# A change to a kernel

A Trainium2 kernel in raw Bass. Each change is traced through the code before it is run; then its result is given, and at the end why.

## The inputs

From the reference program:

~~~python
kernel_name = 'mk_gnn_preln_d2_gnn_r64_512ac5'
~~~

The reference program's inputs, by name, type and shape:

~~~text
x: float32 [100000, 128]
src: int32 [25000]
dst: int32 [25000]
edge_attr_128: float32 [25000, 128]
L0_gnn_msg_W1: float32 [384, 128]
L0_gnn_msg_b1: float32 [128]
L0_gnn_msg_W2: float32 [128, 128]
L0_gnn_msg_b2: float32 [128]
L0_gnn_upd_W1: float32 [256, 128]
L0_gnn_upd_b1: float32 [128]
L0_gnn_upd_W2: float32 [128, 128]
L0_gnn_upd_b2: float32 [128]
L0_gnn_ln_gamma: float32 [128]
L0_gnn_ln_beta: float32 [128]
L1_gnn_u: float32 [64, 128]
L1_gnn_W1a: float32 [256, 256]
L1_gnn_b1a: float32 [256]
L1_gnn_W1b: float32 [256, 128]
L1_gnn_b1b: float32 [128]
L1_gnn_W2a: float32 [384, 256]
L1_gnn_b2a: float32 [256]
L1_gnn_W2b: float32 [256, 128]
L1_gnn_b2b: float32 [128]
~~~

## The kernel

This version passes the check below. Parts that the changes do not touch are left out, as marked.

~~~python
from contextlib import ExitStack
import concourse.bass as bass
from concourse import mybir
F32 = mybir.dt.float32
BF16 = mybir.dt.bfloat16
I32 = mybir.dt.int32
ALU = mybir.AluOpType
ACT = mybir.ActivationFunctionType
P = 128
TILES = 4
GROUP = TILES * P
LN_EPS = 1e-5
NO_ROW = 1 << 20
class At:
    def __init__(self, turn, slot, per):
        self.turn, self.slot, self.per = turn, slot, per
    @staticmethod
    def number(i, per):
        return At(i // per, i % per, per)
    def __add__(self, lag):
        return At(self.turn + (self.slot + lag) // self.per, (self.slot + lag) % self.per, self.per)
    @property
    def index(self):
        return self.turn * self.per + self.slot
    @property
    def done(self):
        return self.turn * self.per + (self.slot + 1)
    def ring(self, n):
        return self.slot % n
    def uses(self, n, each=1):
        return self.turn * (self.per // n * each) + (self.slot // n + 1) * each
    def inside(self, groups):
        return not isinstance(self.turn, int) or 0 <= self.index < groups
    def quarter(self):
        return self.slot % 4, At(self.turn, self.slot // 4, self.per // 4)
def steps(eng, body, first, end, loop_turns, per):
    a, b = loop_turns
    if b > a:
        for i in range(first, a * per):
            body(At.number(i, per))
        with eng.Fori(a, b) as turn:
            for slot in range(per):
                body(At(turn, slot, per))
    for i in range(b * per if b > a else first, end):
        body(At.number(i, per))
def ring_landed(g, n, dmas=1):
    return g.uses(n, 16 * dmas)
def build(nc, x, edge_attr_T, src_cols, dst_cols, next_cols, dst_rows, prev_rows,
          msg_W1, msg_b1, msg_W2, msg_b2, upd_W1, upd_b1, upd_W2, upd_b2, ln_gamma, ln_beta,
          glob_u, W1a, b1a, W1b, b1b, W2a, b2a, W2b, b2b, out):
    n_nodes, D = x.shape
    NG = -(-n_nodes // GROUP)
# ... lines 53 to 60 stand in the diff
    carry_d = nc.dram_tensor("carry_scratch", [3, EG + 1], F32, kind="Internal").ap()
    ctx = ExitStack()
    with ctx:
        def sb(name, shape, dt=F32):
            return ctx.enter_context(nc.sbuf_tensor(name, shape, dt))
        def sem(name):
            return ctx.enter_context(nc.semaphore(name))
        def sems(prefix, names):
            return {n: sem(f"{prefix}_{n}") for n in names.split()}
        def slot_sems(name, n):
            return [sem(f"{name}{k}") for k in range(n)]
        ident = sb("ident", [P, P])
        eps = sb("eps", [P, 1])
        gamma_b = sb("gamma_b", [P, P])
        beta_b = sb("beta_b", [P, P])
        b2b_b = sb("b2b_b", [P, P])
        msg_W1s = sb("msg_W1s", [P, 3, P])
        msg_W2s = sb("msg_W2s", [P, 1, P])
        upd_W1s = sb("upd_W1s", [P, 2, P])
        upd_W2s = sb("upd_W2s", [P, 1, P])
        W1as = sb("W1as", [P, 2, 2 * P])
        W1bs = sb("W1bs", [P, 2, P])
        W2as = sb("W2as", [P, 3, 2 * P])
        W2bs = sb("W2bs", [P, 2, P])
        cols = sb("cols", [P, 10])
        MSG_B1, MSG_B2, UPD_B1, B1A, B1B, B2A, GLOB = 0, 1, 2, 3, 5, 6, 8
        b2a_full = sb("b2a_full", [P, 2])
        ones3 = sb("ones3", [3, P], BF16)
        bias_f = sb("bias_f", [1, 2, P])
        bias_rest = sb("bias_rest", [1, 2, 2, P])
        bias_parts = sb("bias_parts", [1, 3, 2, GROUP], BF16)
        bias_rows = sb("bias_rows", [3, 2, GROUP], BF16)
        UPD_B2, B2B = 0, 1
        dstc = sb("dstc", [P, EG, TILES], I32)
# ... lines 95 to 121 stand in the diff
        b_zT, b_sum, b_agg, b_same, b_rcount = take(2), take(2), take(2), take(2), take(2)
# ... lines 123 to 128 stand in the diff
                    return [sb(f"{name}_{what}{k}", [P, 12, *shape]) for k in range(2)]
                self.stats = two("stats", 6)
                self.both, self.diff, self.sq = two("both"), two("diff"), two("sq")
# ... lines 132 to 134 left out
        bank = [ctx.enter_context(nc.psum_tensor(f"bank{k}", big, F32)) for k in range(8)]
        hT_ps, v0_ps, v1_ps, o_ps, d_ps = bank[0:5]
        a_ps = bank[5:8]
        weights_in, bias_cols_in, edge_lists_in, bias_rows_in = map(
            sem, ("weights_in", "bias_cols_in", "edge_lists_in", "bias_rows_in"))
        ident_ready, const_ready, bias_chain, glob_ready, b2a_ready, norms_clear = map(
            sem, ("ident_ready", "const_ready", "bias_chain", "glob_ready", "b2a_ready", "norms_clear"))
        L = sems("lists", "idx idx_out same count ends_out ends_in carry carry_out carry_in rcount rcount_out")
        N = sems("n", "stats link var sd norms xn hT_ps hT u_ps uT d_ps t that scaled xb x1 "
                      "x1n h1T_ps h1T v0_ps v1_ps v0T v1T o_ps out")
        n_x_in, n_x1_stored, n_out_stored = slot_sems("n_x_in", 4), slot_sems("n_x1_stored", 8), slot_sems("n_out_stored", 2)
# ... lines 146 to 160 stand in the diff
                eng.wait_ge(s, 16 * dmas * len(range(k, groups, len(slots))))
        def first_phase_done(eng):
            eng.wait_ge(N["out"], NG)
            eng.wait_ge(A["new"], EG)
# ... lines 165 to 172 stand in the diff
                    eng.lower_val(count_)
# ... lines 174 to 179 stand in the diff
            rows = t[n_nodes - GROUP:n_nodes, :] if last_group(g) else t[bass.ds(g.index * GROUP, GROUP), :]
            return rows.rearrange("(p j) f -> p (j f)", p=P)
        def edge_rows(t, g):
            return t[bass.ds(g.index * GROUP, GROUP), :].rearrange("(j p) f -> p j f", p=P)
        def tiles(t):
            return t[:, :].rearrange("p (j f) -> p j f", j=TILES)
        def tile(t, j):
            return t[:, j * P:(j + 1) * P]
        def list_row(t, g):
            return t[bass.ds(g.index, 1), :].broadcast_to([P, GROUP])
        def idx_cols(t, g):
            return t[bass.ds(g.index, 1), :, :].rearrange("o p j -> (o p) j")
# ... lines 192 to 234 stand in the diff
                    if (g + -4).inside(NG):
# ... lines 236 to 241 stand in the diff
                    r = f.ring(2)
                    if (f + -2).inside(EG):
                        sp.wait_ge(a_xs_in[r], ring_landed(f + -2, 2, TILES))
                        sp.wait_ge(a_xd_in[r], ring_landed(f + -2, 2, TILES))
                    sp.dma_start(srcidx[r][:, :], idx_cols(src_cols, f)).then_inc(a_idx_in[r], 16)
                    sp.dma_start(dstidx[r][:, :], idx_cols(dst_cols, f)).then_inc(a_idx_in[r], 16)
                f = e
                if q == 1 and f.inside(EG):
                    if (f + -1).inside(EG):
                        sp.wait_ge(A["sum"], (f + -1).done)
                    sp.dma_start(a_same[0][:, :], list_row(same_d, f)).then_inc(a_same_in[0], 16)
                f = e + -2
                if q == 2 and f.inside(EG):
                    sp.wait_ge(A["new"], f.done)
                    sp.dma_start(edge_rows(x1_edge, f), tiles(a_new[0])).then_inc(a_stored[0], 16)
                f = e + 1
                if q == 3 and f.inside(EG):
                    r = f.ring(2)
                    if (f + -2).inside(EG):
                        sp.wait_ge(A["m_ps"], (f + -2).done)
                    sp.dma_start(a_attrT[r][:, :], edge_attr_T[:, bass.ds(f.index * GROUP, GROUP)]).then_inc(a_attr_in[r], 16)
                g = i + -3
                if g.inside(NG):
                    sp.wait_ge(N["x1"], g.done)
                    if last_group(g):
                        p = g + -1
                        sp.wait_ge(n_x1_stored[p.ring(8)], ring_landed(p, 8))
                    sp.dma_start(node_rows(x1, g), n_x1[g.ring(8)][:, :]).then_inc(n_x1_stored[g.ring(8)], 16)
                g = i + -8
                if g.inside(NG):
                    sp.wait_ge(N["out"], g.done)
                    if last_group(g):
# ... lines 274 to 297 stand in the diff
                    if (g + -4).inside(EG):
                        sp.wait_ge(B["xb"], (g + -4).done)
                        sp.wait_ge(B["xdn"], (g + -4).done)
                    sp.dma_start(tiles(b_xd[r]), edge_rows(x1_edge, g)).then_inc(b_xd_in[r], 16)
                g = i + 1
                if g.inside(EG):
# ... lines 304 to 306 left out
                    sp.dma_start(b_attrT[r][:, :], edge_attr_T[:, bass.ds(g.index * GROUP, GROUP)]).then_inc(b_attr_in[r], 16)
                g = i
                if g.inside(EG):
# ... lines 310 to 312 left out
                    sp.dma_start(b_same[r][:, :], list_row(same_d, g)).then_inc(b_same_in[r], 16)
                    sp.dma_start(b_rcount[r][:, :], list_row(rcount_d, g)).then_inc(b_same_in[r], 16)
                    r = g.ring(4)
# ... lines 316 to 322 stand in the diff
        def _(pe):
            def transpose4(ps, src):
                for j in range(TILES):
                    last = pe.transpose(tile(ps, j), tile(src, j), ident[:, :])
# ... lines 327 to 341 left out
            pe.wait_ge(weights_in, 16 * N_WEIGHT_DMAS)
            pe.wait_ge(bias_cols_in, 16 * N_COL_DMAS)
# ... lines 344 to 351 left out
            def step(i):
# ... lines 353 to 414 left out
            def edge_step(i):
# ... lines 416 to 418 left out
                if g.inside(EG):
                    r = g.ring(2)
                    pe.wait_ge(B["sT"], g.done)
                    pe.wait_ge(b_attr_in[r], ring_landed(g, 2))
                    product(m_ps[0], W1as, 0, [(0, b_sT[r]), (1, b_attrT[r])])
                    product(m_ps[1], W1as, 1, [(0, b_sT[r]), (1, b_attrT[r])]).then_inc(B["m_ps"], 1)
                g = i + -1
                if g.inside(EG):
# ... lines 427 to 430 left out
                    product(u_ps[1], W2as, 1, [(0, b_dT[r]), (1, b_agg[r])]).then_inc(B["u_ps"], 1)
                g = i
                if g.inside(EG):
                    r = g.ring(2)
                    pe.wait_ge(B["mT"], g.done)
                    product(z_ps, W1bs, 0, [(0, b_mT[0][r]), (1, b_mT[1][r])]).then_inc(B["z_ps"], 1)
# ... lines 437 to 444 left out
                if g.inside(EG):
                    r = g.ring(2)
                    if (g + -1).inside(EG):
                        pe.wait_ge(B["new"], (g + -1).done)
# ... lines 449 to 455 stand in the diff
            def relu(out_, in_, bias=None):
                if bias is None:
                    return act.activation(out_[:, :], in_[:, :], ACT.Relu)
                return act.activation(out_[:, :], in_[:, :], ACT.Relu, bias=bias)
            def col(k):
                return cols[:, k:k + 1]
            def root(norms, r):
                return act.activation(norms.sd[r][:, :], norms.sumsq[r][:, :], ACT.Sqrt, bias=eps[:, :], scale=1.0 / D)
            def norm(norms, r, stream, dst, src):
                for j in range(TILES):
                    c = stream * TILES + j
# ... lines 467 to 472 stand in the diff
            def step(i):
                q, e = i.quarter()
# ... lines 475 to 481 left out
                if q == 1 and f.inside(EG):
                    act.wait_ge(A["u_ps"], f.done)
                    relu(a_uT[0], a_ps[2], col(UPD_B1)).then_inc(A["uT"], 1)
# ... lines 485 to 489 left out
                if g.inside(NG):
                    act.wait_ge(N["u_ps"], g.done)
                    relu(n_uT[g.ring(2)], v0_ps, col(UPD_B1)).then_inc(N["uT"], 1)
# ... lines 493 to 496 left out
                if g.inside(NG):
                    if (g + -2).inside(NG):
                        act.wait_ge(N["scaled"], (g + -2).done)
                    norm(node_norms, b.ring(2), 1, n_that[g.ring(2)], n_t[g.ring(2)]).then_inc(N["that"], 1)
# ... lines 501 to 539 left out
            def edge_step(i):
# ... lines 541 to 543 left out
                if g.inside(EG):
# ... lines 545 to 547 left out
                    relu(b_mT[1][r], m_ps[1], col(B1A + 1)).then_inc(B["mT"], 1)
# ... lines 549 to 555 left out
                if g.inside(EG):
# ... lines 557 to 560 left out
                    act.activation(b_zT[r][:, :], z_ps[:, :], ACT.Identity, bias=col(B1B)).then_inc(B["zT"], 1)
# ... lines 562 to 566 left out
                if g.inside(EG):
                    r = g.ring(2)
                    act.wait_ge(B["s_ps"], g.done)
                    relu(b_sT[r], ta_ps).then_inc(B["sT"], 1)
# ... lines 571 to 577 stand in the diff
            def stats(norms, r, stream, src):
                for j in range(TILES):
                    last = dve.bn_stats(norms.stats[r][:, stream * TILES + j, :], tile(src, j))
                return last
            def variances(norms, r, link, n):
                s = norms.stats[r]
                dve.tensor_tensor(norms.both[r][:, :], s[:, :, 2], s[:, :, 5], ALU.add)
                dve.tensor_tensor(norms.diff[r][:, :], s[:, :, 1], s[:, :, 4], ALU.subtract).then_inc(link, 1)
                dve.wait_ge(link, 3 * n - 2)
                dve.scalar_tensor_tensor(out=norms.mean[r][:, :], in0=norms.diff[r][:, :], scalar=-0.5, in1=s[:, :, 1],
                                         op0=ALU.mult, op1=ALU.add)
                dve.scalar_tensor_tensor(out=norms.sq[r][:, :], in0=norms.diff[r][:, :], scalar=D / 4.0,
                                         in1=norms.diff[r][:, :], op0=ALU.mult, op1=ALU.mult).then_inc(link, 1)
                dve.wait_ge(link, 3 * n - 1)
                return dve.tensor_tensor(norms.sumsq[r][:, :], norms.sq[r][:, :], norms.both[r][:, :], ALU.add)
            def invert(norms, r, link, n):
                dve.reciprocal(norms.rstd[r][:, :], norms.sd[r][:, :]).then_inc(link, 1)
# ... lines 595 to 610 left out
            dve.memset(zeros_r, 0.0).then_inc(const_ready, 1)
            dve.wait_ge(const_ready, 1)
            dve.wait_ge(bias_cols_in, 16 * N_COL_DMAS)
# ... lines 614 to 617 left out
            for k in range(3):
                for b in range(2):
                    dve.tensor_copy(wide(k)[:, b, :, :],
                                    rests[k][:, b, :].unsqueeze(1).broadcast_to([1, TILES, P])).then_inc(bias_chain, 1)
                n += 2
                dve.wait_ge(bias_chain, n)
                if k < 2:
                    dve.tensor_tensor(rests[k + 1], rests[k], wide(k)[:, :, 0, :], ALU.subtract).then_inc(bias_chain, 1)
                    n += 1
                    dve.wait_ge(bias_chain, n)
            dve.wait_ge(glob_ready, 1)
            dve.tensor_tensor(b2a_full[:, :], bank[0][:, 0:2], cols[:, B2A:B2A + 2], ALU.add).then_inc(b2a_ready, 1)
            dve.wait_ge(edge_lists_in, 64)
            dve.tensor_tensor(samec[:, :, :], dstc[:, :, :], nextc[:, :, :], ALU.is_equal).then_inc(L["idx"], 1)
            dve.wait_ge(L["idx"], 1)
# ... lines 633 to 654 stand in the diff
                if b.inside(NG + 5):
                    dve.wait_ge(N["sd"], b.done)
                    invert(node_norms, b.ring(2), N["link"], b.done).then_inc(N["norms"], 1)
                g = i + 1
                if g.inside(NG):
                    norm(node_norms, b.ring(2), 0, n_xn[g.ring(4)], n_x[g.ring(4)]).then_inc(N["xn"], 1)
# ... lines 661 to 669 left out
                if g.inside(NG):
                    dve.wait_ge(N["o_ps"], g.done)
                    if (g + -2).inside(NG):
                        dve.wait_ge(n_out_stored[g.ring(2)], ring_landed(g + -2, 2))
# ... lines 674 to 699 left out
                if g.inside(NG):
                    dve.wait_ge(N["x1"], g.done)
# ... lines 702 to 711 left out
                if q == 2 and eb.inside(EG):
                    dve.wait_ge(a_xs_in[eb.ring(2)], ring_landed(eb, 2, TILES))
                    stats(edge_norms, eb.ring(2), 0, a_xs[eb.ring(2)])
                    dve.wait_ge(a_xd_in[eb.ring(2)], ring_landed(eb, 2, TILES))
                    stats(edge_norms, eb.ring(2), 1, a_xd[eb.ring(2)]).then_inc(A["stats"], 1)
                f = e + -1
                if q == 3 and f.inside(EG):
                    dve.wait_ge(A["o_ps"], f.done)
                    dve.scalar_tensor_tensor(out=a_t[0][:, :], in0=a_xdn[f.ring(2)][:, :], scalar=0.0,
                                             in1=a_ps[2][:, :], op0=ALU.max, op1=ALU.add).then_inc(A["t"], 1)
                if q == 3 and eb.inside(EG + 2):
                    if f.inside(EG):
                        dve.wait_ge(A["t"], f.done)
                        stats(edge_norms, eb.ring(2), 2, a_t[0]).then_inc(A["t_stats"], 1)
                        dve.wait_ge(A["t_stats"], f.done)
# ... lines 727 to 733 stand in the diff
                if g.inside(EG):
                    r = g.ring(2)
                    dve.wait_ge(b_same_in[r], ring_landed(g, 2, 2))
                    dve.wait_ge(B["zT"], g.done)
                    before = 0.0
                    if (g + -1).inside(EG):
                        dve.wait_ge(B["sum"], (g + -1).done)
                        before = b_sum[1 - r][:, GROUP - 1:GROUP]
                    dve.tensor_tensor_scan(b_sum[r][:, :], b_same[r][:, :], b_zT[r][:, :], before, ALU.mult, ALU.add
                                           ).then_inc(B["sum"], 1)
                    dve.wait_ge(B["sum"], g.done)
                    dve.tensor_tensor(b_agg[r][:, :], b_sum[r][:, :], b_rcount[r][:, :], ALU.mult).then_inc(B["agg"], 1)
                g = i + 1
                if g.inside(EG):
# ... lines 748 to 750 left out
                    norm(edge_norms, r, 0, b_xsn[r], b_xs[g.ring(4)]).then_inc(B["xsn"], 1)
                    norm(edge_norms, r, 1, b_xdn[r], b_xd[g.ring(4)]).then_inc(B["xdn"], 1)
                g = i + 2
                if g.inside(EG):
                    r = g.ring(2)
                    dve.wait_ge(b_src_in[g.ring(4)], ring_landed(g, 4, TILES))
                    stats(edge_norms, r, 0, b_xs[g.ring(4)])
                    dve.wait_ge(b_xd_in[g.ring(4)], ring_landed(g, 4))
# ... lines 759 to 762 left out
                if g.inside(EG):
                    dve.wait_ge(B["o_ps"], g.done)
                    dve.wait_ge(B["xb"], g.done)
                    if (g + -4).inside(EG):
                        dve.wait_ge(b_scattered[g.ring(4)], ring_landed(g + -4, 4, TILES))
# ... lines 768 to 774 stand in the diff
            pool.memset(ident[:, :], 0.0).then_inc(ident_ready, 1)
# ... lines 776 to 784 stand in the diff
                pool.indirect_dma_start(out=tile(dst, j), out_offset=None, in_=table,
                                        in_offset=bass.IndirectOffsetOnAxis(ap=idx[:, j:j + 1], axis=0)
                                        ).then_inc(semaphore, 16)
            def scatter(table, idx, src, semaphore):
                for j in range(TILES):
                    pool.indirect_dma_start(out=table, in_=tile(src, j), in_offset=None,
                                            out_offset=bass.IndirectOffsetOnAxis(ap=idx[:, j:j + 1], axis=0),
                                            bounds_check=n_nodes - 1, oob_is_err=False).then_inc(semaphore, 16)
            def step(i):
                q, e = i.quarter()
                g = i + -2
                if g.inside(NG):
                    s = g.ring(2)
                    pool.wait_ge(N["that"], g.done)
                    over_tiles(n_scaled[s], n_that[s], gamma_b, ALU.mult).then_inc(N["scaled"], 1)
                    pool.wait_ge(N["scaled"], g.done)
# ... lines 801 to 807 stand in the diff
                if f.inside(EG):
                    first = q in (1, 3)
                    if first:
                        waits = [(a_idx_in[r], ring_landed(f, 2, 2))]
                        if (f + -2).inside(EG):
                            waits.append((A["xsn" if q == 1 else "xdn"], (f + -2).done))
                            if q == 3:
                                waits.append((A["xb"], (f + -2).done))
                        wait_all(pool, waits)
                    for j in ((0, 1) if first else (2, 3)):
# ... lines 818 to 821 left out
                if q == 2 and e.inside(EG):
                    pool.wait_ge(a_xd_in[e.ring(2)], ring_landed(e, 2, TILES))
                    if (e + -2).inside(EG):
                        pool.wait_ge(A["new"], (e + -2).done)
                    over_tiles(a_xb[e.ring(2)], a_xd[e.ring(2)], beta_b, ALU.add).then_inc(A["xb"], 1)
                f = e + -2
                if q == 1 and f.inside(EG):
# ... lines 829 to 831 left out
                    over_tiles(a_scaled[0], a_that[0], gamma_b, ALU.mult).then_inc(A["scaled"], 1)
                    pool.wait_ge(A["scaled"], f.done)
                    if (f + -1).inside(EG):
# ... lines 835 to 855 stand in the diff
                    r = g.ring(4)
                    waits = [(b_idx_in[r], ring_landed(g, 4))]
                    if (g + -4).inside(EG):
# ... lines 859 to 865 stand in the diff
                    pool.wait_ge(b_xd_in[r], ring_landed(g, 4))
                    if (g + -4).inside(EG):
                        pool.wait_ge(B["new"], (g + -4).done)
                    over_tiles(b_xb[r], b_xd[r], b2b_b, ALU.add).then_inc(B["xb"], 1)
                g = i + -3
                if g.inside(EG):
# ... lines 872 to 878 stand in the diff
    import concourse.bacc as bacc
    from concourse.bass_utils import run_bass_kernel_spmd
    a = {k: np.ascontiguousarray(v) for k, v in inputs.items()}
    n_edges = a["src"].shape[0]
    groups = -(-n_edges // GROUP)
    pad = groups * GROUP - n_edges
    def padded(v, fill):
        return np.concatenate([v, np.full((pad,) + v.shape[1:], fill, v.dtype)])
    def columns(v):
        return np.ascontiguousarray(v.reshape(groups, TILES, P).transpose(0, 2, 1))
    dst, none = a["dst"], np.full(1, -1, a["dst"].dtype)
# ... lines 890 to 908 left out
~~~

## The check

Each version is built for the chip and then run in the instruction-level simulator with its race detector on. The run must end, and the outputs must be finite and agree with the reference within bounds. A version can fail by a data race, a semaphore race, a deadlock, NaN or inf, wrong values, a read of memory that it has not written, or a refusal by the build. The simulator fills memory that was never written with NaN and refuses most reads of bytes that still belong to an earlier tile.

## Change 1, to the kernel above

~~~diff
--- before.py
+++ after.py
@@ -53,8 +53,12 @@
     EG = src_cols.shape[0]
     n_edges = EG * GROUP
     assert D == P and NG > 12 and EG >= 8
-    x1 = nc.dram_tensor("x1_scratch", [n_nodes, D], F32, kind="Internal").ap()
-    x1_edge = nc.dram_tensor("x1_edge_scratch", [n_edges, D], F32, kind="Internal").ap()
+    x1_table = nc.dram_tensor("x1_scratch", [n_nodes + n_edges, D], F32, kind="Internal").ap()
+    x1, x1_edge = x1_table[0:n_nodes, :], x1_table[n_nodes:n_nodes + n_edges, :]
+    MAP_COLS = -(-n_nodes // P)
+    row_map = nc.dram_tensor("row_map_scratch", [P * MAP_COLS, 1], I32, kind="Internal").ap()
+    edge_row_d = nc.dram_tensor("edge_row_scratch", [EG, P, TILES], I32, kind="Internal").ap()
+    src_row_d = nc.dram_tensor("src_row_scratch", [EG, P, TILES], I32, kind="Internal").ap()
     same_d = nc.dram_tensor("same_scratch", [EG, GROUP], F32, kind="Internal").ap()
     rcount_d = nc.dram_tensor("rcount_scratch", [EG, GROUP], F32, kind="Internal").ap()
     rowidx_d = nc.dram_tensor("rowidx_scratch", [EG, P, TILES], I32, kind="Internal").ap()
@@ -95,27 +99,29 @@
         nextc = sb("nextc", [P, EG, TILES], I32)
         samec = sb("samec", [P, EG, TILES])
         rowidx = sb("rowidx", [P, EG, TILES], I32)
+        edge_row = sb("edge_row", [P, EG, TILES], I32)
+        own_row = sb("own_row", [P, MAP_COLS], I32)
         ends = sb("ends", [1, 2, EG])
         carries = sb("carries", [1, EG + 1])
         carry_in = sb("carry_in", [EG, 1])
         big = [P, GROUP]
         n_taken = [0]
-        room = [sb(f"room{k}", big) for k in range(62)]
+        room = [sb(f"room{k}", big) for k in range(64)]
         def take(n):
             n_taken[0] += n
             return room[n_taken[0] - n:n_taken[0]]
-        (dstr, prevr, samer, ones_r, zeros_r, count, through, count2, count3, rcount) = [
-            room[40 + k][0:EG, :].bitcast(I32) if k < 2 else room[40 + k][0:EG, :] for k in range(10)]
+        dstr, prevr = (sb(w, [EG, GROUP], I32)[:, :] for w in ("dstr", "prevr"))
+        samer, ones_r, zeros_r, count, through, count2, count3, rcount = (
+            sb(w, [EG, GROUP])[:, :] for w in ("samer", "ones_r", "zeros_r", "count", "through", "count2", "count3", "rcount"))
         n_x, n_xn, n_x1 = take(4), take(4), take(8)
         n_out, n_x1n = take(2), take(2)
-        n_t, n_that, n_scaled, n_xb = take(2), take(2), take(2), take(2)
+        n_t, n_that, n_scaled, n_xb = take(2), take(2), take(2), take(4)
         n_hT, n_uT, n_h1T, n_v0T, n_v1T = take(2), take(2), take(2), take(2), take(2)
         a_xs, a_xd, a_xsn, a_xdn, a_xb = take(2), take(2), take(1), take(2), take(2)
         a_attrT, a_sT, a_dT = take(2), take(1), take(2)
         a_mT, a_zT, a_sum, a_uT = take(1), take(1), take(2), take(1)
         a_t, a_that, a_scaled, a_new, a_same = take(1), take(1), take(1), take(1), take(1)
         n_taken[0] = 0
-        p_rows = take(4)
         b_xs, b_xd, b_xb, b_new = take(4), take(4), take(4), take(4)
         b_xsn, b_xdn, b_attrT, b_sT, b_dT = take(2), take(2), take(2), take(2), take(2)
         b_mT, b_uT = [take(2), take(2)], [take(2), take(2)]
@@ -123,6 +129,8 @@
         srcidx = [sb(f"srcidx_{k}", [P, TILES], I32) for k in range(4)]
         dstidx = [sb(f"dstidx_{k}", [P, TILES], I32) for k in range(2)]
         outidx = [sb(f"outidx_{k}", [P, TILES], I32) for k in range(4)]
+        map_idx = [sb(f"map_idx_{k}", [P, TILES], I32) for k in range(2)]
+        map_rows = [sb(f"map_rows_{k}", [P, TILES], I32) for k in range(2)]
         class Norms:
             def __init__(self, name):
                 def two(what, *shape):
@@ -146,15 +154,19 @@
         A = sems("a", "stats t_stats link var sd norms xsn xdn s_ps d_ps sT dT m_ps mT z_ps zT sum u_ps uT o_ps xb t that scaled new")
         a_idx_in, a_xs_in, a_xd_in, a_attr_in = (slot_sems(f"a_{w}_in", 2) for w in ("idx", "xs", "xd", "attr"))
         a_same_in, a_stored = slot_sems("a_same_in", 1), slot_sems("a_stored", 1)
-        p_rows_in, p_scattered = slot_sems("p_rows_in", 4), slot_sems("p_scattered", 4)
+        map_own_ready, map_own_in = sem("map_own_ready"), sem("map_own_in")
+        map_set_in, map_set, map_get_in, map_got, map_stored = (
+            slot_sems(f"map_{w}", 2) for w in ("set_in", "set", "get_in", "got", "stored"))
         B = sems("b", "stats link var sd norms xsn xdn s_ps d_ps sT dT m_ps mT z_ps zT sum agg u_ps uT o_ps xb new")
         b_src_in, b_scattered, b_outidx_in = (slot_sems(f"b_{w}", 4) for w in ("src_in", "scattered", "outidx_in"))
         b_idx_in, b_xd_in, b_attr_in, b_same_in = (slot_sems(f"b_{w}_in", n) for w, n in (("idx", 4), ("xd", 4), ("attr", 2), ("same", 2)))
         N_WEIGHT_DMAS = 11
         N_COL_DMAS = 11
-        A_STEPS = (-8, max(NG + 9, 4 * (EG + 2)))
+        MAP_TURNS = -(-EG // 4)
+        A_STEPS = (-8, max(NG + 9, 4 * (EG + 2), 8 * MAP_TURNS + 2 * (EG + 1)))
         A_LOOP = (2, min((NG - 4) // 8, (EG - 2) // 2))
-        P_STEPS, P_LOOP = (0, EG + 1), (1, EG // 4)
+        SET_STEPS, SET_LOOP = (0, 8 * MAP_TURNS), (2, min(A_LOOP[1], (EG - 1) // 4))
+        GET_STEPS, GET_LOOP = (8 * MAP_TURNS, A_STEPS[1]), (MAP_TURNS + 1, A_LOOP[1])
         B_STEPS, B_LOOP = (-4, EG + 3), (1, (EG - 4) // 4)
         def all_landed(eng, slots, groups, dmas=1):
             for k, s in enumerate(slots):
@@ -165,8 +177,6 @@
             all_landed(eng, n_x1_stored, NG)
             all_landed(eng, n_out_stored, NG)
             all_landed(eng, a_stored, EG)
-        def patch_done(eng):
-            all_landed(eng, p_scattered, EG, TILES)
         def wait_all(eng, pairs):
             for _, count_ in pairs:
                 if not isinstance(count_, int):
@@ -174,6 +184,9 @@
             eng.wait_ge(ident_ready, 2)
             for semaphore, count_ in pairs:
                 eng.wait_ge(semaphore, count_)
+        NO_LOOP = (0, 0)
+        def map_group(i):
+            return At(i.turn, i.slot // 2, 4)
         def last_group(g):
             return isinstance(g.turn, int) and g.index == NG - 1
         def node_rows(t, g):
@@ -192,43 +205,48 @@
         block = ctx.enter_context(nc.Block())
         @block.sync
         def _(sp):
-            for col, src, k in ((MSG_B1, msg_b1, 1), (MSG_B2, msg_b2, 1), (UPD_B1, upd_b1, 1), (B1A, b1a, 2),
-                                (B1B, b1b, 1), (B2A, b2a, 2), (GLOB, glob_u[0, :], 1)):
-                for h in range(k):
-                    sp.dma_start(cols[:, col + h:col + h + 1],
-                                 src[h * P:(h + 1) * P].rearrange("(p o) -> p o", o=1)).then_inc(bias_cols_in, 16)
-            sp.dma_start(bias_f[:, UPD_B2, :], upd_b2.rearrange("(o f) -> o f", o=1)).then_inc(bias_cols_in, 16)
-            sp.dma_start(bias_f[:, B2B, :], b2b.rearrange("(o f) -> o f", o=1)).then_inc(bias_cols_in, 16)
-            for dst, src in ((gamma_b, ln_gamma), (beta_b, ln_beta), (b2b_b, b2b)):
-                sp.dma_start(dst[:, :], src.rearrange("(o f) -> o f", o=1).broadcast_to([P, P])).then_inc(weights_in, 16)
-            for dst, src in ((msg_W1s, msg_W1), (msg_W2s, msg_W2), (upd_W1s, upd_W1), (upd_W2s, upd_W2),
-                             (W1as, W1a), (W1bs, W1b), (W2as, W2a), (W2bs, W2b)):
-                sp.dma_start(dst[:, :, :], src.rearrange("(k p) n -> p k n", p=P)).then_inc(weights_in, 16)
             sp.dma_start(dstc[:, :, :], dst_cols.rearrange("g p j -> p g j")).then_inc(edge_lists_in, 16)
             sp.dma_start(nextc[:, :, :], next_cols.rearrange("g p j -> p g j")).then_inc(edge_lists_in, 16)
             sp.dma_start(dstr, dst_rows).then_inc(edge_lists_in, 16)
             sp.dma_start(prevr, prev_rows).then_inc(edge_lists_in, 16)
-            sp.wait_ge(bias_chain, 8)
-            for k in range(3):
-                sp.dma_start(bias_rows[k:k + 1, :, :], bias_parts[:, k, :, :]).then_inc(bias_rows_in, 16)
-            sp.wait_ge(L["idx"], 2)
-            sp.dma_start(rowidx_d.rearrange("g p j -> p g j"), rowidx[:, :, :]).then_inc(L["idx_out"], 16)
-            sp.wait_ge(L["same"], 1)
-            sp.dma_start(same_d, samer).then_inc(L["idx_out"], 16)
-            sp.wait_ge(L["count"], 2)
-            sp.dma_start(carry_d[0:1, 0:EG].rearrange("o g -> g o"), count[:, GROUP - 1:GROUP]).then_inc(L["ends_out"], 16)
-            sp.dma_start(carry_d[1:2, 0:EG].rearrange("o g -> g o"), through[:, GROUP - 1:GROUP]).then_inc(L["ends_out"], 16)
-            sp.wait_ge(L["ends_out"], 32)
-            sp.dma_start(ends[:, 0, :], carry_d[0:1, 0:EG]).then_inc(L["ends_in"], 16)
-            sp.dma_start(ends[:, 1, :], carry_d[1:2, 0:EG]).then_inc(L["ends_in"], 16)
-            sp.wait_ge(L["carry"], 2)
-            sp.dma_start(carry_d[2:3, :], carries[:, :]).then_inc(L["carry_out"], 16)
-            sp.wait_ge(L["carry_out"], 16)
-            sp.dma_start(carry_in[:, :], carry_d[2:3, 0:EG].rearrange("o g -> g o")).then_inc(L["carry_in"], 16)
-            sp.wait_ge(L["rcount"], 3)
-            sp.dma_start(rcount_d, rcount).then_inc(L["rcount_out"], 16)
-            sp.wait_ge(L["idx_out"], 32)
-            sp.wait_ge(L["rcount_out"], 16)
+            def bias_loads():
+                for col, src, k in ((MSG_B1, msg_b1, 1), (MSG_B2, msg_b2, 1), (UPD_B1, upd_b1, 1), (B1A, b1a, 2),
+                                    (B1B, b1b, 1), (B2A, b2a, 2), (GLOB, glob_u[0, :], 1)):
+                    for h in range(k):
+                        sp.dma_start(cols[:, col + h:col + h + 1],
+                                     src[h * P:(h + 1) * P].rearrange("(p o) -> p o", o=1)).then_inc(bias_cols_in, 16)
+                sp.dma_start(bias_f[:, UPD_B2, :], upd_b2.rearrange("(o f) -> o f", o=1)).then_inc(bias_cols_in, 16)
+                sp.dma_start(bias_f[:, B2B, :], b2b.rearrange("(o f) -> o f", o=1)).then_inc(bias_cols_in, 16)
+            def list_stores(i):
+                if i == -2:
+                    sp.wait_ge(L["idx"], 2)
+                    sp.dma_start(rowidx_d.rearrange("g p j -> p g j"), rowidx[:, :, :]).then_inc(L["idx_out"], 16)
+                    sp.wait_ge(L["same"], 1)
+                    sp.dma_start(same_d, samer).then_inc(L["idx_out"], 16)
+                    sp.wait_ge(map_own_ready, 2)
+                    sp.dma_start(row_map.rearrange("(p c) o -> p (c o)", p=P), own_row[:, :]).then_inc(map_own_in, 16)
+                    sp.dma_start(edge_row_d.rearrange("g p j -> p g j"), edge_row[:, :, :]).then_inc(L["idx_out"], 16)
+                    sp.wait_ge(bias_chain, 8)
+                    for k in range(3):
+                        sp.dma_start(bias_rows[k:k + 1, :, :], bias_parts[:, k, :, :]).then_inc(bias_rows_in, 16)
+                    sp.wait_ge(L["idx_out"], 48)
+                if i == 2:
+                    sp.wait_ge(L["count"], 2)
+                    sp.dma_start(carry_d[0:1, 0:EG].rearrange("o g -> g o"), count[:, GROUP - 1:GROUP]).then_inc(L["ends_out"], 16)
+                    sp.dma_start(carry_d[1:2, 0:EG].rearrange("o g -> g o"), through[:, GROUP - 1:GROUP]).then_inc(L["ends_out"], 16)
+                if i == 3:
+                    sp.wait_ge(L["ends_out"], 32)
+                    sp.dma_start(ends[:, 0, :], carry_d[0:1, 0:EG]).then_inc(L["ends_in"], 16)
+                    sp.dma_start(ends[:, 1, :], carry_d[1:2, 0:EG]).then_inc(L["ends_in"], 16)
+                if i == 6:
+                    sp.wait_ge(L["carry"], 2)
+                    sp.dma_start(carry_d[2:3, :], carries[:, :]).then_inc(L["carry_out"], 16)
+                if i == 7:
+                    sp.wait_ge(L["carry_out"], 16)
+                    sp.dma_start(carry_in[:, :], carry_d[2:3, 0:EG].rearrange("o g -> g o")).then_inc(L["carry_in"], 16)
+                if i == 10:
+                    sp.wait_ge(L["rcount"], 3)
+                    sp.dma_start(rcount_d, rcount).then_inc(L["rcount_out"], 16)
             def step(i):
                 g = i + 3
                 if g.inside(NG):
@@ -236,6 +254,8 @@
                         sp.wait_ge(N["xb"], (g + -4).done)
                         sp.wait_ge(N["xn"], (g + -4).done)
                     sp.dma_start(n_x[g.ring(4)][:, :], node_rows(x, g)).then_inc(n_x_in[g.ring(4)], 16)
+                if isinstance(i.turn, int):
+                    list_stores(i.index)
                 q, e = i.quarter()
                 f = e + 2
                 if q == 0 and f.inside(EG):
@@ -274,24 +294,44 @@
                         p = g + -1
                         sp.wait_ge(n_out_stored[p.ring(2)], ring_landed(p, 2))
                     sp.dma_start(node_rows(out, g), n_out[g.ring(2)][:, :]).then_inc(n_out_stored[g.ring(2)], 16)
-            steps(sp, step, *A_STEPS, A_LOOP, 8)
-            def patch_step(i):
-                g = i
-                if g.inside(EG):
-                    r = g.ring(4)
-                    if (g + -4).inside(EG):
-                        wait_all(sp, [(p_scattered[r], ring_landed(g + -4, 4, TILES))])
-                    sp.dma_start(tiles(p_rows[r]), edge_rows(x1_edge, g)).then_inc(p_rows_in[r], 16)
-                    sp.dma_start(outidx[r][:, :], idx_cols(rowidx_d, g)).then_inc(p_rows_in[r], 16)
+            def map_set_step(i):
+                step(i)
+                m = map_group(i) + 1
+                if i.slot % 2 == 0 and m.inside(EG):
+                    r = m.ring(2)
+                    if (m + -2).inside(EG):
+                        wait_all(sp, [(map_set[r], ring_landed(m + -2, 2, TILES))])
+                    sp.dma_start(map_idx[r][:, :], idx_cols(rowidx_d, m)).then_inc(map_set_in[r], 16)
+                    sp.dma_start(map_rows[r][:, :], idx_cols(edge_row_d, m)).then_inc(map_set_in[r], 16)
+            def map_get_step(i):
+                step(i)
+                m = map_group(i) + (1 - 4 * MAP_TURNS)
+                if i.slot % 2 == 0 and m.inside(EG):
+                    r = m.ring(2)
+                    if (m + -2).inside(EG):
+                        wait_all(sp, [(map_got[r], ring_landed(m + -2, 2, TILES))])
+                    sp.dma_start(map_idx[r][:, :], idx_cols(src_cols, m)).then_inc(map_get_in[r], 16)
+                m = map_group(i) + (-1 - 4 * MAP_TURNS)
+                if i.slot % 2 == 0 and m.inside(EG):
+                    r = m.ring(2)
+                    wait_all(sp, [(map_got[r], ring_landed(m, 2, TILES))])
+                    sp.dma_start(idx_cols(src_row_d, m), map_rows[r][:, :]).then_inc(map_stored[r], 16)
+            first = SET_STEPS[0] - 2
+            steps(sp, step, A_STEPS[0], first, NO_LOOP, 8)
+            bias_loads()
+            steps(sp, map_set_step, first, SET_STEPS[1], SET_LOOP, 8)
+            all_landed(sp, map_set, EG, TILES)
+            sp.dma_start(map_idx[0][:, :], idx_cols(src_cols, At.number(0, 4))).then_inc(map_get_in[0], 16)
+            steps(sp, map_get_step, *GET_STEPS, GET_LOOP, 8)
             first_phase_done(sp)
-            steps(sp, patch_step, *P_STEPS, P_LOOP, 4)
+            all_landed(sp, map_stored, EG)
             def edge_step(i):
                 g = i + 4
                 if g.inside(EG):
                     r = g.ring(4)
                     if (g + -4).inside(EG):
                         sp.wait_ge(b_src_in[r], ring_landed(g + -4, 4, TILES))
-                    sp.dma_start(srcidx[r][:, :], idx_cols(src_cols, g)).then_inc(b_idx_in[r], 16)
+                    sp.dma_start(srcidx[r][:, :], idx_cols(src_row_d, g)).then_inc(b_idx_in[r], 16)
                 g = i + 3
                 if g.inside(EG):
                     r = g.ring(4)
@@ -316,7 +356,6 @@
                     if (g + -4).inside(EG):
                         sp.wait_ge(b_scattered[r], ring_landed(g + -4, 4, TILES))
                     sp.dma_start(outidx[r][:, :], idx_cols(rowidx_d, g)).then_inc(b_outidx_in[r], 16)
-            patch_done(sp)
             steps(sp, edge_step, *B_STEPS, B_LOOP, 4)
             all_landed(sp, b_scattered, EG, TILES)
         @block.tensor
@@ -449,7 +488,6 @@
                     pe.wait_ge(B["uT"], g.done)
                     rows_product(d_ps, None, [b_uT[0][r], b_uT[1][r]], W2bs).then_inc(B["o_ps"], 1)
             first_phase_done(pe)
-            patch_done(pe)
             steps(pe, edge_step, *B_STEPS, B_LOOP, 4)
         @block.scalar
         def _(act):
@@ -467,6 +505,11 @@
                     last = act.activation(tile(dst, j), tile(src, j), ACT.Identity,
                                           bias=norms.shift[r][:, c:c + 1], scale=norms.rstd[r][:, c:c + 1])
                 return last
+            for dst, src in ((gamma_b, ln_gamma), (beta_b, ln_beta), (b2b_b, b2b)):
+                act.dma_start(dst[:, :], src.rearrange("(o f) -> o f", o=1).broadcast_to([P, P])).then_inc(weights_in, 16)
+            for dst, src in ((upd_W1s, upd_W1), (upd_W2s, upd_W2), (W2as, W2a), (W2bs, W2b),
+                             (msg_W1s, msg_W1), (msg_W2s, msg_W2), (W1as, W1a), (W1bs, W1b)):
+                act.dma_start(dst[:, :, :], src.rearrange("(k p) n -> p k n", p=P)).then_inc(weights_in, 16)
             act.wait_ge(const_ready, 1)
             act.wait_ge(bias_cols_in, 16 * N_COL_DMAS)
             act.wait_ge(b2a_ready, 1)
@@ -571,7 +614,6 @@
                     act.wait_ge(B["d_ps"], g.done)
                     relu(b_dT[r], tb_ps).then_inc(B["dT"], 1)
             first_phase_done(act)
-            patch_done(act)
             steps(act, edge_step, *B_STEPS, B_LOOP, 4)
         @block.vector
         def _(dve):
@@ -633,22 +675,24 @@
             dve.scalar_tensor_tensor(out=rowidx[:, :, :], in0=samec[:, :, :], scalar=float(NO_ROW), in1=dstc[:, :, :],
                                      op0=ALU.mult, op1=ALU.add).then_inc(L["idx"], 1)
             dve.tensor_tensor(samer, dstr, prevr, ALU.is_equal).then_inc(L["same"], 1)
-            dve.wait_ge(L["same"], 1)
-            dve.tensor_tensor_scan(count, samer, ones_r, 0.0, ALU.mult, ALU.add).then_inc(L["count"], 1)
-            dve.tensor_tensor_scan(through, samer, zeros_r, 1.0, ALU.mult, ALU.add).then_inc(L["count"], 1)
-            dve.wait_ge(L["ends_in"], 32)
-            dve.tensor_tensor_scan(carries[:, 1:EG + 1], ends[:, 1, :], ends[:, 0, :], 0.0, ALU.mult, ALU.add
-                                   ).then_inc(L["carry"], 2)
-            dve.wait_ge(L["carry_in"], 16)
-            dve.scalar_tensor_tensor(out=count2, in0=through, scalar=carry_in[:, 0:1], in1=count,
-                                     op0=ALU.mult, op1=ALU.add).then_inc(L["rcount"], 1)
-            dve.wait_ge(L["rcount"], 1)
-            dve.tensor_scalar(count3, count2, 1.0, None, ALU.max).then_inc(L["rcount"], 1)
-            dve.wait_ge(L["rcount"], 2)
-            dve.reciprocal(rcount, count3).then_inc(L["rcount"], 1)
             dve.wait_ge(norms_clear, 4)
-            dve.wait_ge(L["idx_out"], 32)
-            dve.wait_ge(L["rcount_out"], 16)
+            def edge_counts(i):
+                if i == 1:
+                    dve.wait_ge(L["same"], 1)
+                    dve.tensor_tensor_scan(count, samer, ones_r, 0.0, ALU.mult, ALU.add).then_inc(L["count"], 1)
+                    dve.tensor_tensor_scan(through, samer, zeros_r, 1.0, ALU.mult, ALU.add).then_inc(L["count"], 1)
+                if i == 5:
+                    dve.wait_ge(L["ends_in"], 32)
+                    dve.tensor_tensor_scan(carries[:, 1:EG + 1], ends[:, 1, :], ends[:, 0, :], 0.0, ALU.mult, ALU.add
+                                           ).then_inc(L["carry"], 2)
+                if i == 9:
+                    dve.wait_ge(L["carry_in"], 16)
+                    dve.scalar_tensor_tensor(out=count2, in0=through, scalar=carry_in[:, 0:1], in1=count,
+                                             op0=ALU.mult, op1=ALU.add).then_inc(L["rcount"], 1)
+                    dve.wait_ge(L["rcount"], 1)
+                    dve.tensor_scalar(count3, count2, 1.0, None, ALU.max).then_inc(L["rcount"], 1)
+                    dve.wait_ge(L["rcount"], 2)
+                    dve.reciprocal(rcount, count3).then_inc(L["rcount"], 1)
             def step(i):
                 q, e = i.quarter()
                 b = i + 1
@@ -727,7 +771,17 @@
                     if eb.inside(EG):
                         dve.wait_ge(A["stats"], eb.done)
                     variances(edge_norms, eb.ring(2), A["link"], eb.done).then_inc(A["var"], 1)
-            steps(dve, step, *A_STEPS, A_LOOP, 8)
+                g = i
+                if g.inside(NG):
+                    if (g + -4).inside(NG):
+                        dve.wait_ge(N["x1"], (g + -4).done)
+                    dve.tensor_tensor(tiles(n_xb[g.ring(4)]), tiles(n_x[g.ring(4)]), beta_b[:, :].unsqueeze(1).broadcast_to([P, TILES, P]),
+                                      ALU.add).then_inc(N["xb"], 1)
+                if isinstance(i.turn, int):
+                    edge_counts(i.index)
+            steps(dve, step, A_STEPS[0], 0, NO_LOOP, 8)
+            dve.wait_ge(weights_in, 16 * N_WEIGHT_DMAS)
+            steps(dve, step, 0, A_STEPS[1], A_LOOP, 8)
             def edge_step(i):
                 d_ps = bank[3]
                 g = i + -1
@@ -768,7 +822,6 @@
                     dve.tensor_tensor(b_new[g.ring(4)][:, :], d_ps[:, :], b_xb[g.ring(4)][:, :], ALU.add
                                       ).then_inc(B["new"], 1)
             first_phase_done(dve)
-            patch_done(dve)
             steps(dve, edge_step, *B_STEPS, B_LOOP, 4)
         @block.gpsimd
         def _(pool):
@@ -776,9 +829,9 @@
             pool.wait_ge(ident_ready, 1)
             pool.affine_select(out=ident[:, :], in_=ident[:, :], compare_op=ALU.not_equal, fill=1.0, base=0,
                                pattern=[[-1, P]], channel_multiplier=1).then_inc(ident_ready, 1)
-            pool.wait_ge(weights_in, 16 * N_WEIGHT_DMAS)
-            pool.wait_ge(L["idx_out"], 32)
-            pool.wait_ge(L["rcount_out"], 16)
+            pool.iota(own_row[:, :], pattern=[[1, MAP_COLS]], base=0, channel_multiplier=MAP_COLS).then_inc(map_own_ready, 1)
+            pool.iota(edge_row[:, :, :], pattern=[[GROUP, EG], [P, TILES]], base=n_nodes, channel_multiplier=1
+                      ).then_inc(map_own_ready, 1)
             def over_tiles(dst, src, row, op):
                 return pool.tensor_tensor(tiles(dst), tiles(src), row[:, :].unsqueeze(1).broadcast_to([P, TILES, P]), op)
             def gather(dst, table, idx, j, semaphore):
@@ -801,7 +854,8 @@
                     if (g + -8).inside(NG):
                         pool.wait_ge(N["out"], (g + -8).done)
                         pool.wait_ge(n_x1_stored[g.ring(8)], ring_landed(g + -8, 8))
-                    pool.tensor_tensor(n_x1[g.ring(8)][:, :], n_scaled[s][:, :], n_xb[s][:, :], ALU.add
+                    pool.wait_ge(N["xb"], g.done)
+                    pool.tensor_tensor(n_x1[g.ring(8)][:, :], n_scaled[s][:, :], n_xb[g.ring(4)][:, :], ALU.add
                                        ).then_inc(N["x1"], 1)
                 f = e + 2 if q else e + 1
                 r = f.ring(2)
@@ -835,21 +889,38 @@
                         pool.wait_ge(a_stored[0], ring_landed(f + -1, 1))
                     pool.tensor_tensor(a_new[0][:, :], a_scaled[0][:, :], a_xb[f.ring(2)][:, :], ALU.add
                                        ).then_inc(A["new"], 1)
-                g = i
-                if g.inside(NG):
-                    pool.wait_ge(n_x_in[g.ring(4)], ring_landed(g, 4))
-                    if (g + -2).inside(NG):
-                        pool.wait_ge(N["x1"], (g + -2).done)
-                    over_tiles(n_xb[g.ring(2)], n_x[g.ring(4)], beta_b, ALU.add).then_inc(N["xb"], 1)
-            steps(pool, step, *A_STEPS, A_LOOP, 8)
-            def patch_step(i):
-                g = i + -1
-                if g.inside(EG):
-                    r = g.ring(4)
-                    wait_all(pool, [(p_rows_in[r], ring_landed(g, 4, 2))])
-                    scatter(x1, outidx[r], p_rows[r], p_scattered[r])
+            def map_set_step(i):
+                m = map_group(i)
+                r, half = m.ring(2), i.slot % 2
+                if m.inside(EG):
+                    if half == 0:
+                        wait_all(pool, [(map_set_in[r], ring_landed(m, 2, 2))])
+                    for j in (2 * half, 2 * half + 1):
+                        pool.indirect_dma_start(out=row_map, in_=map_rows[r][:, j:j + 1], in_offset=None,
+                                                out_offset=bass.IndirectOffsetOnAxis(ap=map_idx[r][:, j:j + 1], axis=0),
+                                                bounds_check=n_nodes - 1, oob_is_err=False).then_inc(map_set[r], 16)
+                step(i)
+            def map_get_step(i):
+                m = map_group(i) + -4 * MAP_TURNS
+                r, half = m.ring(2), i.slot % 2
+                if m.inside(EG):
+                    if half == 0:
+                        waits = [(map_get_in[r], ring_landed(m, 2))]
+                        if (m + -2).inside(EG):
+                            waits.append((map_stored[r], ring_landed(m + -2, 2)))
+                        wait_all(pool, waits)
+                    for j in (2 * half, 2 * half + 1):
+                        pool.indirect_dma_start(out=map_rows[r][:, j:j + 1], out_offset=None, in_=row_map,
+                                                in_offset=bass.IndirectOffsetOnAxis(ap=map_idx[r][:, j:j + 1], axis=0)
+                                                ).then_inc(map_got[r], 16)
+                step(i)
+            steps(pool, step, A_STEPS[0], 0, NO_LOOP, 8)
+            pool.wait_ge(weights_in, 16 * N_WEIGHT_DMAS)
+            pool.wait_ge(map_own_in, 16)
+            steps(pool, map_set_step, *SET_STEPS, SET_LOOP, 8)
+            all_landed(pool, map_set, EG, TILES)
+            steps(pool, map_get_step, *GET_STEPS, GET_LOOP, 8)
             first_phase_done(pool)
-            steps(pool, patch_step, *P_STEPS, P_LOOP, 4)
             def edge_step(i):
                 g = i + 3
                 if g.inside(EG):
@@ -859,7 +930,7 @@
                         waits.append((B["xsn"], (g + -4).done))
                     wait_all(pool, waits)
                     for j in range(TILES):
-                        gather(b_xs[r], x1, srcidx[r], j, b_src_in[r])
+                        gather(b_xs[r], x1_table, srcidx[r], j, b_src_in[r])
                 g = i + 1
                 if g.inside(EG):
                     r = g.ring(4)
@@ -872,7 +943,6 @@
                     r = g.ring(4)
                     wait_all(pool, [(B["new"], g.done), (b_outidx_in[r], ring_landed(g, 4))])
                     scatter(out, outidx[r], b_new[r], b_scattered[r])
-            patch_done(pool)
             steps(pool, edge_step, *B_STEPS, B_LOOP, 4)
 def kernel(**inputs):
     import numpy as np
~~~

### Trace

1. Hunks in order.
- DRAM: `x1` and `x1_edge` become slices of `x1_table`; `row_map`, `edge_row_d` and `src_row_d` are new.
- SBUF: `edge_row`, `own_row`, `map_idx` and `map_rows` are new. `room` grows from 62 to 64, ten list tensors leave it, `n_xb` gets 4 slots and `p_rows` goes.
- Semaphores and ranges: `map_*` replace `p_*`; `SET_*`/`GET_*` are added; `patch_done` goes.
- SP: weight loads leave, bias loads move to step -2, list traffic moves into `list_stores(i)`, and map steps are wrapped around `step`. Phase B reads `src_row_d`.
- ACT issues the weight DMAs.
- DVE: counts move into `edge_counts(i)`, and it now writes `n_xb`.
- Pool: two iotas, map scatter and gather, gather from `x1_table`, start-up waits changed.

2. Room count. Phase A takes 16 + 4 + 10 + 10 = 40 for nodes, then 9 + 5 + 5 + 5 = 24 for edges, giving 64, which matches `room`. Each slot is 2048 bytes, so this is 128 KiB, plus 20 KiB for ten list tensors. Weights take about 10.5 KiB and bias tiles about 11 KiB. Visible growth stays far from the limit of about 208 KiB.

3. Row numbers. `edge_row` holds `n_nodes + 512*g + 128*j + p`; `edge_rows` stores with "(j p)", the same order, and the edge part of `x1_table` starts at `n_nodes`. `own_row` holds `p*MAP_COLS + c`, stored with "(p c)", so each entry equals its own row. Rows with `NO_ROW` added exceed `bounds_check=n_nodes - 1` and are skipped. Values agree with the old patching of `x1`.

4. Set phase. SP at i=-2 is turn -1, slot 6, so `map_group(i)+1` is 0; at i=0 it loads m=1. Pool uses m=0 at i=0 and i=1, four scatters, `map_set[0]` reaching 64. SP at i=2 wants m=2 and waits `map_set[0]` >= 64 before overwriting slot 0. In the loop the largest m is 4*b <= EG-1, so the symbolic `inside` is safe. Does the scatter meet the identity store? `pool.wait_ge(map_own_in, 16)` precedes it.

5. Get phase. `all_landed(sp, map_set, ...)` and the same on Pool precede the first gather. m=0 is loaded explicitly; at i=8*MAP_TURNS SP loads m=1. Pool m=2 waits `map_stored[0]` >= 16 for the reuse of `map_rows`. SP stores m only after `map_got`. The last m=EG-1 is stored at i=8*MAP_TURNS+2*EG, inside the new `A_STEPS` end. Phase B reads `src_row_d` after `all_landed(sp, map_stored, EG)`.

6. `n_xb` on DVE. Slot reuse: g=4 waits `N["x1"]` >= 1, and Pool's x1 of group 0 has then read slot 0. Pool waits `N["xb"]` at g.done. SP waits `N["xb"]` and `N["xn"]` of g-4 before reloading `n_x`. `beta_b` is covered by DVE's `weights_in` wait before step 0. The `n_x_in` wait lies in left-out DVE lines, but the printed DVE `norm` reads the same `n_x` one step earlier in that queue. Operands are SBUF on both inputs.

7. Deadlock at start-up? SP steps -8 to -3 print no reachable wait, since every lagged group is negative. ACT issues weights before waiting. SP at -2 waits `L["idx"]`, which DVE gives after `glob_ready` from PE; whether PE waits on `bias_rows_in` before that is left out (344 to 351), so nothing is concluded there. `map_own_ready` reaches 2 before Pool's first wait on weights.

8. Deadlock in the list chain? DVE i=1 gives `L["count"]`=2; SP i=2 stores ends; SP i=3 loads them; DVE i=5 waits `ends_in` 32. SP at i=3 needs `xb` of group 2, produced at DVE step 2. SP i=6 waits `carry` 2 from DVE i=5; SP i=7 loads `carry_in`; DVE i=9 uses it; SP i=10 waits `rcount` 3. Each wait looks to an earlier step, and all these i lie below 16, so they are static trips.

9. Removed waits. SP, DVE and Pool each lose `L["idx_out"]` and `L["rcount_out"]`. `idx_out` now collects rowidx, same and edge_row, 48, and `sp.wait_ge(L["idx_out"], 48)` stands before their loads on SP. For `patch_done`, its scatter is gone; the gather needs `x1` and `x1_edge`, which `first_phase_done` covers through `n_x1_stored` and `a_stored`.

10. What replaces the `rcount_out` wait? The store is `sp.dma_start(rcount_d, rcount).then_inc(L["rcount_out"], 16)` at i=10. The reader is in phase B on SP: `sp.dma_start(b_rcount[r][:, :], list_row(rcount_d, g)).then_inc(b_same_in[r], 16)`. Between them SP waits in `first_phase_done`: `N["out"]`, `A["new"]`, `n_x1_stored`, `n_out_stored`, `a_stored`; then `map_stored`. None is incremented by the rcount store. No new line waits on `rcount_out`; the old start-up waits were its printed ones.

11. Could the shared SP queue order the two? The Trainium skill's page on DMA bandwidth and descriptors says that two DMAs through the same engine are not ordered, that a later DMA may read stale data an earlier one writes, and that the completion semaphore is the ordering available. So the write of `rcount_d` and the read of its first row g=0 have no order. In time the store is likely long landed, so values would come out right; the missing order remains. The code itself waits elsewhere for same-queue stores, for example `ends_out` and `carry_out` before reloading.

12. Remaining counts. Weights: 3 + 8 = 11 on ACT, matching `N_WEIGHT_DMAS`. Bias: 9 columns + 2 rows = 11, matching `N_COL_DMAS`. `outidx` in phase B has its own `b_outidx_in`.

13. Weighing. Map traffic, ring reuse and start-up close on printed lines. The one open place is `rcount_d`: written at step 10, read in phase B, its completion semaphore waited on by nobody. A race between two DRAM accesses is the forecast; the doubt is whether the detector takes same-queue DMAs or the long gap as order.

Verdict before the run: it fails with a data race (chance of passing: 24 in 100).

### Result

The version failed with a semaphore race.

~~~text
SemaphoreRace: The program ends on core 0 but no engine of the core is ordered after these semaphore increments. Wait for each on core 0 before the program ends (a plain Pool drain also waits for Pool's own DMAs):
  semaphore $120 lists_rcount_out: SP (I-187) (incremented it to 16)
~~~

## Trying a fix

Step 10 found it: `lists_rcount_out`, semaphore $120, is `L["rcount_out"]`, and I-187, which brings it to 16, is SP's store into `rcount_d`. One SP wait before phase B's loads orders both the reload and the program's end.

~~~diff
--- before.py
+++ after.py
@@ -326,4 +326,5 @@
             first_phase_done(sp)
             all_landed(sp, map_stored, EG)
+            sp.wait_ge(L["rcount_out"], 16)
             def edge_step(i):
                 g = i + 4
~~~

SP issues the only store on this semaphore at step 10, well before the new wait, so 16 is reachable and no deadlock follows. SP alone loads `rcount_d` in phase B, so its wait also covers that read. No space is added. The remaining risk is a second fault, in the map traffic or in the DRAM slices of `x1_table`, that the end-of-program message hid; the message lists only this semaphore. Chance of passing: 88 in 100.

The patched version passed the check.

The pass confirms that SP's wait for 16 is reachable and that no second fault stood behind the first for this check; the patched version was not run on a chip. The patch cures the fault: the wait stands ahead of SP's phase B loads of `rcount_d`, so it orders the reload as well as the end. No part of the change is given up.

## Why change 1 failed

The deciding rule comes from the message: each DMA's increment must have an engine ordered after it when the program ends. Before the change, start-up waits on SP, DVE and Pool did this. Harm on a chip is unclear: by the Trainium skill's DMA page an increment lands after its engine's earlier writes, and the later `node_rows` stores, which SP awaits, likely use all 16 engines and so cover the store.

The trace in hindsight. Step 10 had the omission, but step 13 forecast a DRAM race from it. Neither asked whether an increment that nobody awaits is itself a failure. Listing each `then_inc` against its waits would have raised that question, since the code ends even its last scatters with `all_landed(sp, b_scattered, EG, TILES)`.

Step 11 went too far in "the write of `rcount_d` and the read of its first row g=0 have no order". It cited the no-order rule without testing the strongly ordered semaphore writes of the later stores that `first_phase_done` awaits. The message reports no data race on `rcount_d`; whether the checker counts those stores as an order is not shown.

Step 13 also claims too much in "Map traffic, ring reuse and start-up close on printed lines". Step 7 had left PE's start-up waits open, and step 5 never bounded the symbolic groups of the get loop as step 4 did for the set loop. That bound does hold: `A_LOOP[1]` is at most `(EG - 2) // 2`, which never exceeds `MAP_TURNS + (EG - 1) // 4`. Neither gap caused this failure.

To carry over. When a change removes waits on a semaphore, list every remaining wait on that name: under this checker a DMA's increment that no engine of the core is ordered after when the program ends fails by itself, apart from any race on the data.
